# A change to a kernel

A Trainium2 kernel in raw Bass. Each change is traced through the code before it is run; then its result is given, and at the end why.

## The inputs

From the reference program:

~~~python
kernel_name = 'mk_xattn_ffn_d1_seqx_r4_3f722a'
~~~

The reference program's inputs, by name, type and shape:

~~~text
x: float32 [4, 512, 256]
ctx_1024: float32 [4, 512, 256]
L0_xattn_igate_kernel: float32 [768, 8]
L0_xattn_igate_bias: float32 [8]
L0_xattn_fgate_kernel: float32 [768, 8]
L0_xattn_fgate_bias: float32 [8]
L0_ffn_w_router: float32 [256, 32]
L0_ffn_w_gate: float32 [32, 256, 256]
L0_ffn_w_up: float32 [32, 256, 256]
L0_ffn_w_down: float32 [32, 256, 256]
~~~

## The kernel

This version passes the check below. Parts that the changes do not touch are left out, as marked.

~~~python
from contextlib import ExitStack
import concourse.bass as bass
from concourse import mybir
ALU = mybir.AluOpType
ACT = mybir.ActivationFunctionType
F32 = mybir.dt.float32
BF16 = mybir.dt.bfloat16
I32 = mybir.dt.int32
U32 = mybir.dt.uint32
AX_X = mybir.AxisListType.X
P = 128
NEG = -1.0e30
LN_EPS = 1e-5
NORM_EPS = 1e-6
def build(nc, x, ctx_in, ik, ib, fk, fb, w_router, w_gate, w_up, w_down, consts, out):
    B, S, D = x.shape
    NH = ik.shape[1]
    HD = D // NH
    H1 = HD + 1
    CH = S // P
    NT = B * CH
    G = D // P
    HG = P // HD
    E = w_gate.shape[0]
    T = B * S
    C = -(-5 * T // (4 * E))
# ... lines 27 to 32 stand in the diff
    xbuf = nc.dram_tensor("xbuf", [SLOTS, ROW], F32).ap()
    x_t = x.rearrange("b (c p) d -> p (b c) d", p=P)
# ... lines 35 to 37 left out
    with ExitStack() as stack:
        def sb(name, shape, dt=F32):
            return stack.enter_context(nc.sbuf_tensor(name, shape, dt))
        def psum(name, shape, dt=F32):
            return stack.enter_context(nc.psum_tensor(name, shape, dt))
        def sem(name):
            return stack.enter_context(nc.semaphore(name))
        W = sb("W", [P, NSLOT, 3, G, D])
        Wflat = W[:].rearrange("p s m g d -> p s (m g d)")
        rowsX = sb("rowsX", [P, NT, ROW])
        ctxN = sb("ctxN", [P, NT, D])
        qkT = sb("qkT", [P, 2 * G, T])
        qT, kT = qkT[:, 0:G, :], qkT[:, G:2 * G, :]
        decay = sb("decay", [P, 5, NH * P])
        xn = decay[:, 3, :].rearrange("p (n d) -> p n d", d=D)
        st1 = sb("st1", [P, NT, 6])
        mv1 = sb("mv1", [P, NT, 2])
        ve = sb("ve", [P, 4, NH * H1 + CW - H1])
        vp = sb("vp", [P, 2, NH, H1])
        carried = sb("carried", [P, NH, H1])
        hs = sb("hs", [P, 4, NH, H1])
        sq = sb("sq", [P, 2, NH, HD])
        qm = sb("qm", [P, 2, G, HG, P])
        xt = sb("xt", [P, 2, D])
        xtT = sb("xtT", [P, 2, G, P])
# ... lines 63 to 74 stand in the diff
        hotsum = sb("hotsum", [P, E], BF16)
        hotpart = sb("hotpart", [P, E], BF16)
        rsm = sb("rsm", [P, 8, CH])
        slot = sb("slot", [P, NT], U32)
# ... lines 79 to 85 stand in the diff
        xinit = sb("xinit", [P, ROW])
        ident = cst[:, 0:P]
        o = P
        blockmask = cst[:, o:o + G * HG * H1]; o += G * HG * H1
        headrow = cst[:, o:o + P]; o += P
        bgmask = cst[:, o:o + B * G]; o += B * G
# ... lines 92 to 103 stand in the diff
        pool_f = qkT[:].rearrange("p a t -> p (a t)")
        NR = 16
# ... lines 106 to 113 left out
        extT = cut(2 * G * CW).rearrange("p (e g c) -> p e g c", e=2, g=G)
        esil = cut(2 * G * C).rearrange("p (e g c) -> p e g c", e=2, g=G)
        ehT = cut(2 * G * C).rearrange("p (e g c) -> p e g c", e=2, g=G)
        pq = psum("pq", [P, 4, 512])
        pown = psum("pown", [P, 512])
# ... lines 119 to 125 stand in the diff
            return (pmisc if n <= NT - LAG else pq[:, n % 4])[:, 0:G * P]
        def log_ps(n):
            return (pmisc if n <= NT - LAG else pq[:, n % 4])[:, G * P:G * P + CW]
        cnt_ps = pmisc[:, 256 + CW:256 + CW + CH * E]
        x_in = [sem(f"x_in{b}") for b in range(B)]
        c_in = [sem(f"c_in{b}") for b in range(B)]
        cst_in, par_in, par_in2 = sem("cst_in"), sem("par_in"), sem("par_in2")
        w_in = [sem(f"w_in{s}") for s in range(NSLOT)]
        init_set, init_out = sem("init_set"), sem("init_out")
        cstb_set, ones_set = sem("cstb_set"), sem("ones_set")
        ln1_ready, xn_ready, tr1_ready, qk_copied = sem("ln1_ready"), sem("xn_ready"), sem("tr1_ready"), sem("qk_copied")
        rstd1_ready = sem("rstd1_ready")
        gates_done, gates_copied, gatesT_done, gatesT_copied = (
# ... lines 139 to 145 stand in the diff
        mb_raw, mb_ready = sem("mb_raw"), sem("mb_ready")
        ve_ready, vp_ready = sem("ve_ready"), sem("vp_ready")
        scores_done, exp_done, c_ready = sem("scores_done"), sem("exp_done"), sem("c_ready")
        own_done, early_done, state_done, state_ready = (
            sem("own_done"), sem("early_done"), sem("state_done"), sem("state_ready"))
        fresh_ready, carried_ready, hs_ready = sem("fresh_ready"), sem("carried_ready"), sem("hs_ready")
        sq_ready, z_ready, r_ready = sem("sq_ready"), sem("z_ready"), sem("r_ready")
        scaled_ready = sem("scaled_ready")
        norm_step, var_ready, rstd_ready, xt_ready = (
            sem("norm_step"), sem("var_ready"), sem("rstd_ready"), sem("xt_ready"))
        base_ready = sem("base_ready")
# ... lines 157 to 167 left out
        zeros_set, wg_ready = sem("zeros_set"), sem("wg_ready")
# ... lines 169 to 171 left out
        def chunk(n):
            return slice(n * P, (n + 1) * P)
# ... lines 174 to 176 left out
        def chunks_of(u):
            return 2 if u < PAIRS else 1
# ... lines 179 to 189 left out
        def _(sp):
# ... lines 191 to 208 left out
            sp.dma_start(xbuf.rearrange("(p k) r -> p k r", k=k),
                         xinit[:].unsqueeze(1).broadcast_to([P, k, ROW])).then_inc(init_out, 16)
            def load_expert(e):
                s = e % NSLOT
                for m, w in enumerate((w_gate, w_up, w_down)):
                    sp.dma_start(W[:, s, m, :, :], w[e].rearrange("(p g) f -> p g f", g=G)).then_inc(w_in[s], 16)
            for e in range(NSLOT - LATE):
                load_expert(e)
            def store_base(n):
                sp.wait_ge(base_ready, n + 1)
                sp.dma_start(out_t[:, n, :], base[:, n % 2, :]).then_inc(base_out[n % 2], 16)
# ... lines 220 to 226 stand in the diff
                    r = slice(h * HD, (h + 1) * HD)
# ... lines 228 to 243 stand in the diff
                store_base(n)
            def load_rows(q):
                sp.dma_start(erow[0:C, 4 * q % NR:4 * q % NR + 4, :],
                             xbuf[4 * q * C:4 * (q + 1) * C, :].rearrange("(e c) r -> c e r", c=C)
                             ).then_inc(erow_in[q % 4], 16)
            sp.wait_ge(rows_out, 16 * NT)
            for q in range(NR // 4):
                load_rows(q)
            for e in range(E):
# ... lines 253 to 256 left out
                if e + NSLOT < E:
                    sp.wait_ge(e_y, e + 1)
                    load_expert(e + NSLOT)
            for i in range(4):
                sp.wait_ge(e_stored[i], 16 * (E // 4))
        @block.gpsimd
        def _(pool):
            nc.gpsimd.memset(xinit[:], 0.0).then_inc(init_set, 1)
            pool.wait_ge(init_set, 1)
            nc.gpsimd.iota(xinit[:, D + 3:D + 4].bitcast(I32), pattern=[[0, 1]], base=T,
                           channel_multiplier=0).then_inc(init_set, 1)
            nc.gpsimd.iota(rowsX[:, :, D + 3].bitcast(I32), pattern=[[P, NT]], base=0,
# ... lines 269 to 275 stand in the diff
                pool.wait_ge(ln1_ready, b + 1)
                v = mv1[:, b * CH:(b + 1) * CH, 1]
                nc.gpsimd.tensor_tensor(v, v, neghalf[:, 0:CH], ALU.pow).then_inc(rstd1_ready, 1)
            def broadcast_m(n, s):
                b, c = divmod(n, CH)
                pool.wait_ge(m_in[b], 16)
                if n >= 5:
                    pool.wait_ge(own_done, n - 4)
                for signal, count in ((mb_ready, n),
                                      (r_ready, (s - 1) // 2), (rstd_ready, (s - 2) // 2)):
                    if count > 0:
                        pool.wait_ge(signal, count)
                v = decay[:, n % 5, :].rearrange("p (h i) -> p h i", i=P)
                nc.gpsimd.partition_broadcast(v, m_seq[32 * b:32 * b + 1, :, c, :], channels=P).then_inc(mb_raw, 1)
# ... lines 290 to 296 stand in the diff
            broadcast_m(2, 0)
            def scatter_rows(b):
# ... lines 299 to 331 left out
            for e in range(E + 2):
                if e < E:
# ... lines 334 to 336 left out
                    nc.gpsimd.tensor_tensor(ebase[0:C, e % 4, :], erow[0:C, e % NR, 0:D], ext[0:C, e % 2, :],
                                            ALU.add).then_inc(e_base, 1)
# ... lines 339 to 342 left out
                if d >= 0:
                    pool.wait_ge(e_out, d + 1)
                    nc.gpsimd.indirect_dma_start(
                        out=out_rows, out_offset=bass.IndirectOffsetOnAxis(
                            ap=erow[0:C, d % NR, D + 3:D + 4].bitcast(U32), axis=0),
                        in_=eout[0:C, d % 4, :], in_offset=None, bounds_check=T - 1,
# ... lines 349 to 369 stand in the diff
                    act.wait_ge(c_in[n // CH], 16)
                if n >= 4:
                    act.wait_ge(own_done, n - 3)
                    act.wait_ge(vp_ready, n_state(n - 4))
                nc.scalar.copy(ve[:, n % 4, 0:NH * H1].rearrange("p (h d) -> p h d", h=NH)[:, :, 0:HD],
                               ctxN[:, n, :].rearrange("p (h d) -> p h d", h=NH)).then_inc(ve_ready, 1)
# ... lines 376 to 386 stand in the diff
                if 1 <= u <= PAIRS:
                    act.wait_ge(z_ready, u)
                nc.scalar.activation(sq[:, halves(u)], hs[:, sums_of(u), :, 0:HD], ACT.Square,
                                     scale=float(HD) ** -0.5).then_inc(sq_ready, 1)
            def norm_x1(n):
                act.wait_ge(coef_ready, unit_of(n) + 1)
                if n >= 2:
                    act.wait_ge(xtT_done, n - 1)
                nc.scalar.activation(xt[:, n % 2, :], rowsX[:, n, 0:D], ACT.Identity, bias=bcoef[:, n, 1:2],
                                     scale=rowsX[:, n, D + 1:D + 2]).then_inc(xt_ready, 1)
            def copy_x1(n):
# ... lines 398 to 400 left out
                nc.scalar.copy(xtT[:, n % 2], xtT_ps(n).rearrange("p (g t) -> p g t", g=G)).then_inc(xtT_ready, 1)
            def base_rows(n):
# ... lines 403 to 405 left out
                nc.scalar.activation(base[:, n % 2, :], rowsX[:, n, 0:D], ACT.Identity,
                                     bias=bcoef[:, n, 1:2], scale=bcoef[:, n, 0:1]).then_inc(base_ready, 1)
            def copy_logits(n):
# ... lines 409 to 411 left out
                nc.scalar.copy(logits[:, n % CH, :], log_ps(n)[:, 0:E]).then_inc(log_ready, 1)
            def exp_logits(b):
                act.wait_ge(lexp_in, b + 1)
                nc.scalar.activation(lwork[:, 1], lwork[:, 0], ACT.Exp).then_inc(lexp_ready, 1)
# ... lines 416 to 424 stand in the diff
                    norm_x1(s - LAG)
                if s >= LAG + 1:
# ... lines 427 to 459 left out
            for e in range(E):
# ... lines 461 to 463 left out
                nc.scalar.activation(esil[:, e % 2],
                                     pq[:, e % 2, 0:G * CW].rearrange("p (g c) -> p g c", g=G)[:, :, 0:C],
                                     ACT.Silu).then_inc(e_sil, 1)
        @block.tensor
        def _(pe):
# ... lines 469 to 477 stand in the diff
                    pe.wait_ge(c_in[n // CH], 16)
                pe.wait_ge(xn_ready, n + 1)
                if n >= 4:
                    pe.wait_ge(qk_copied, n - 3)
                for i in range(2 * G):
                    src = xn[:, n % 4, i * P:(i + 1) * P] if i < G else ctxN[:, n, (i - G) * P:(i - G + 1) * P]
                    last = nc.tensor.transpose(pq[:, n % 4, i * P:(i + 1) * P], src, ident)
                last.then_inc(tr1_ready, 1)
                if n == 1:
# ... lines 487 to 497 stand in the diff
                    pe.wait_ge(c_ready, n - 1)
                for g in range(G):
                    last = nc.tensor.matmul(pq[:, 2 * (n % 2) + g, :], kT[:, g, chunk(n)],
# ... lines 501 to 518 stand in the diff
                        w = HG * H1
                        last = nc.tensor.matmul(early[:, g * w:(g + 1) * w], qT[:, g, chunk(n)],
                                                state[:, n_state(n - 1) % 2, g, :], start=True, stop=True)
                    last.then_inc(early_done, 1)
                pe.wait_ge(c_ready, n + 1)
                pe.wait_ge(ve_ready, n + 1)
                if n == 0:
                    pe.wait_ge(gates_copied, 1)
                else:
                    pe.wait_ge(hs_ready, n)
                for h in range(NH):
                    last = nc.tensor.matmul(pown[:, h * H1:h * H1 + CW], decay[:, n % 5, h * P:(h + 1) * P],
                                            ve[:, n % 4, h * H1:h * H1 + CW], start=True, stop=True)
                last.then_inc(own_done, 1)
            def state_sum(n):
# ... lines 534 to 540 left out
                for g in range(G):
                    last = nc.tensor.matmul(pstate[:, g * w:(g + 1) * w], ctxN[:, n, g * P:(g + 1) * P],
# ... lines 543 to 545 left out
            def router(n):
# ... lines 547 to 549 left out
                for g in range(G):
                    last = nc.tensor.matmul(log_ps(n), xtT[:, n % 2, g, :], wr[:, g, :], start=(g == 0),
                                            stop=(g == G - 1))
                last.then_inc(log_done, 1)
            def counts(b):
                pe.wait_ge(hot_ready, b + 1)
                for t in range(CH):
                    o_ = cnt_ps[:, t * E:(t + 1) * E]
                    nc.tensor.matmul(o_, ones, hotsum[:], start=True, stop=False)
                    for u in range(t):
                        nc.tensor.matmul(o_, ones, hot[:, b, u, :], start=False, stop=False)
                    last = nc.tensor.matmul(o_, tri, hot[:, b, t, :], start=False, stop=True)
                last.then_inc(cnt_done, 1)
# ... lines 563 to 569 stand in the diff
            for s in range(NT):
                if s >= 1:
# ... lines 572 to 579 left out
                    outputs(s - 1)
                if s >= LAG:
# ... lines 582 to 587 stand in the diff
            n = NT - LAG
            pe.wait_ge(cnt_read, B - 2)
# ... lines 590 to 607 left out
            def e_transpose(e):
# ... lines 609 to 613 left out
                for g in range(G):
                    last = nc.tensor.transpose(bank[:, g * C:(g + 1) * C], v[:, g, :], ident[0:C, 0:C])
                last.then_inc(e_xtT_done, 1)
            def e_gate_up(e):
# ... lines 618 to 623 left out
                for m in range(2):
                    for j in range(G):
                        o_ = pq[:, e % 2, (m * G + j) * CW:(m * G + j + 1) * CW]
                        for g in range(G):
                            w = W[:, s, m, g, :].rearrange("p (m j) -> p j m", j=G)[:, j, :]
                            last = nc.tensor.matmul(o_, w, extT[:, e % 2, g, :], start=(g == 0), stop=(g == G - 1))
                last.then_inc(e_gu, 1)
            def e_down(e):
# ... lines 632 to 634 left out
                for j in range(G):
                    last = nc.tensor.matmul(pq[0:C, 2 + e % 2, 0:D], ehT[:, e % 2, j, :], W[:, e % NSLOT, 2, j, :],
# ... lines 637 to 651 left out
        def _(dve):
# ... lines 653 to 731 stand in the diff
                dve.wait_ge(scores_done, n + 1)
                dve.wait_ge(exp_done, n + 1)
                V.scalar_tensor_tensor(out=decay[:, n % 5, :],
                                       in0=pq[:, 2 * (n % 2):2 * (n % 2) + 2, :].rearrange("p g i -> p (g i)"),
                                       scalar=float(HD) ** -0.5, in1=decay[:, n % 5, :],
                                       op0=ALU.mult, op1=ALU.mult).then_inc(c_ready, 1)
            def combine(n):
                b, c = divmod(n, CH)
                if n >= 4:
# ... lines 741 to 747 stand in the diff
                    dve.wait_ge(carried_ready, n_state(n - 1))
                    dve.wait_ge(own_done, n + 1)
                    V.tensor_tensor(hs[:, n % 4], ow, carried[:], ALU.add).then_inc(hs_ready, 1)
                else:
                    dve.wait_ge(own_done, n + 1)
                    V.tensor_copy(hs[:, n % 4], ow).then_inc(hs_ready, 1)
            def normalizer(u):
                b, c = divmod(first(u), CH)
                dve.wait_ge(hs_ready, first(u) + chunks_of(u))
# ... lines 757 to 763 stand in the diff
                link(V.tensor_reduce(mean_sq, sq[:, halves(u)], AX_X, ALU.add))
                if u >= 2:
                    dve.wait_ge(r_ready, u - 1)
                V.scalar_tensor_tensor(out=small[:, 2 + u % 2, halves(u)], in0=n0, scalar=1e-6, in1=mean_sq,
                                       op0=ALU.mult, op1=ALU.add).then_inc(z_ready, 1)
            links = [0]
            def link(ins):
                links[0] += 1
                ins.then_inc(route_step, 1)
                dve.wait_ge(route_step, links[0])
            def scaled_values(n):
                b, c = divmod(n, CH)
# ... lines 776 to 782 stand in the diff
            def update_state(n):
# ... lines 784 to 800 left out
                for g in range(G):
                    last = V.scalar_tensor_tensor(out=state[:, k % 2, g, :], in0=state[:, (k - 1) % 2, g, :],
# ... lines 803 to 805 left out
            def residual(u):
# ... lines 807 to 816 left out
                for n in ns:
                    last = V.bn_stats(st2[:, n % 2, :], rowsX[:, n, 0:D])
                link(last)
                for n in ns:
                    last = V.bn_aggr(rowsX[:, n, D:D + 2], st2[:, n % 2, :])
# ... lines 822 to 848 left out
            def place(b):
                fm, pos, over, sl = (rsm[:, i, :] for i in range(2, 6))
                dve.wait_ge(cnt_done, b + 1)
                V.tensor_tensor(lwork[:, 3], cnt_ps.rearrange("p (t e) -> p t e", t=CH), hot[:, b],
                                ALU.mult).then_inc(cnt_read, 1)
# ... lines 854 to 856 left out
                link(V.scalar_tensor_tensor(out=sl, in0=fm, scalar=-float(C), in1=pos, op0=ALU.mult, op1=ALU.add))
                link(V.tensor_tensor(sl, sl, over, ALU.add))
                V.tensor_scalar(slot[:, b * CH:(b + 1) * CH], sl, float(E * C), None, ALU.add).then_inc(slot_ready, 1)
                if b + 1 < B:
# ... lines 861 to 873 stand in the diff
                    choose((s - CHOSEN) // CH)
# ... lines 875 to 882 left out
                if s == NT - 1:
# ... lines 884 to 889 stand in the diff
            residual(PAIRS)
# ... lines 891 to 945 left out
def shape_constants(B, D, NH, E):
    import numpy as np
    HD = D // NH
    G, HG, H1 = D // P, P // HD, HD + 1
    R = B * NH
    p = np.arange(P)
    ident = np.eye(P)
# ... lines 953 to 955 left out
    headrow = (r[:, None] % HG == p[None, :] // HD) * 1.0
    bgmask = (r[:, None] // HG == np.arange(B * G)[None, :]) * 1.0
    rev = np.tile(E - np.arange(E), (P, 1))
    before = (p[:, None] < p[None, :]) * 1.0
    return np.concatenate([ident, blockmask, headrow, bgmask, rev, before, np.ones((P, P)),
                           np.full((P, 2 * NH), -0.5)], axis=1).astype(np.float32)
def kernel(**inputs):
# ... lines 963 to 967 left out
    arrays, args = {}, []
    for name in _INS:
        a = _np.ascontiguousarray(inputs[name])
        arrays[f"in_{name}_dram"] = a
        args.append(nc.dram_tensor(f"in_{name}_dram", a.shape, _mybir.dt.from_np(a.dtype), kind="ExternalInput").ap())
# ... lines 973 to 975 left out
    args.append(nc.dram_tensor("in_consts_dram", c.shape, _mybir.dt.from_np(c.dtype), kind="ExternalInput").ap())
    args.append(nc.dram_tensor("out_0_dram", (b, s, d), _mybir.dt.float32, kind="ExternalOutput").ap())
# ... lines 978 to 980 left out
~~~

## The check

Each version is built for the chip and then run in the instruction-level simulator with its race detector on. The run must end, and the outputs must be finite and agree with the reference within bounds. A version can fail by a data race, a semaphore race, a deadlock, NaN or inf, wrong values, a read of memory that it has not written, or a refusal by the build. The simulator fills memory that was never written with NaN and refuses most reads of bytes that still belong to an earlier tile.

## Change 1, to the kernel above

~~~diff
--- before.py
+++ after.py
@@ -27,6 +27,10 @@
     SLOTS = E * C
     ROW = D + 4
     CW = 96
+    HB = B // 2
+    HN = NT // 2
+    RH = HB * NH
+    R = 32
     NSLOT = 11
     LAG = 5
     CHOSEN = LAG + CH + 1
@@ -63,12 +67,13 @@
         base = sb("base", [P, 2, D])
         state = sb("state", [P, 2, G, HG * H1])
         fresh = sb("fresh", [P, G * HG * H1])
-        tok = sb("tok", [P, CH, P])
+        tok = sb("tok", [P, 2, CH, P])
         chdec = sb("chdec", [P, B * G, 2])
         small = sb("small", [P, 6, 2, NH])
         st2 = sb("st2", [P, 2, 6])
         bcoef = sb("bcoef", [P, NT, 2])
-        gsb = sb("gsb", [P, CH * 2 * B * NH])
+        gsb = sb("gsb", [P, CH, 2, R])
+        chsel = sb("chsel", [P, HB * G, 2])
         logits = sb("logits", [P, CH, E])
         lwork = sb("lwork", [P, 4, CH, E])
         hot = sb("hot", [P, B, CH, E], BF16)
@@ -79,7 +84,7 @@
         wg_in = sb("wg_in", [P, 3 * G, 2, NH])
         wg = sb("wg", [P, 2 * G, CW])
         wr = sb("wr", [P, G, CW])
-        bias = sb("bias", [2 * B * NH, 1])
+        bias = sb("bias", [2 * R, 1])
         NC = consts.shape[1]
         cst = sb("cst", [P, NC])
         cstb = sb("cstb", [P, 2 * P], BF16)
@@ -92,12 +97,12 @@
         rev = cst[:, o:o + E]; o += E
         tri_f = cst[:, o:o + 2 * P]; o += 2 * P
         neghalf = cst[:, o:o + 2 * NH]; o += 2 * NH
-        assert o == NC
+        assert o == NC and R == B * NH and S == 2 * D and CH == 4
         tri, ones = cstb[:, 0:P], cstb[:, P:2 * P]
-        R = B * NH
-        gates_sb, logf, cumf, a_row, m_row, one_row = (
+        one_col = tri_f[:, P:P + 1]
+        gates_sb, logf, cumf, a_row, m_row, neg_row = (
             Wflat[:, NSLOT - 2 + i // 3, (i % 3) * S:(i % 3 + 1) * S] for i in range(6))
-        args = hs[:].rearrange("p a h d -> p (a h d)")[:, 0:S]
+        args = xt[:].rearrange("p n d -> p (n d)")
         m_seq = Wflat[:, NSLOT - 5:NSLOT - 2, :].rearrange("p s n -> p (s n)")[:, 0:CH * NH * P].rearrange(
             "p (h c i) -> p h c i", h=NH, c=CH)
         LATE = 5
@@ -119,7 +124,7 @@
         pearly = psum("pearly", [P, 512])
         pstate = psum("pstate", [P, 512])
         pmisc = psum("pmisc", [P, 512])
-        pgate = pown[:, 0:NT * 2 * NH].rearrange("p (b c g h) -> p c g b h", b=B, c=CH, g=2)
+        gate_bank, row_bank, tok_bank, dec_bank = (pown, pmisc), (pearly, pmisc), (pstate, pmisc), (pearly, pmisc)
         own = pown[:, 0:NH * H1]
         early = pearly[:, 0:NH * H1]
         def xtT_ps(n):
@@ -139,7 +144,7 @@
             sem("gates_done"), sem("gates_copied"), sem("gatesT_done"), sem("gatesT_copied"))
         softplus_ready, gate_step, args_ready, exps_ready = (
             sem("softplus_ready"), sem("gate_step"), sem("args_ready"), sem("exps_ready"))
-        act_gate = sem("act_gate")
+        act_gate, stats1_ready, aggr1_ready = sem("act_gate"), sem("stats1_ready"), sem("aggr1_ready")
         m_ready, m_in = sem("m_ready"), [sem(f"m_in{b}") for b in range(B)]
         tokT_done, tok_ready, chsel_ready, chdec_done, chdec_ready = (
             sem("tokT_done"), sem("tok_ready"), sem("chsel_ready"), sem("chdec_done"), sem("chdec_ready"))
@@ -220,7 +225,7 @@
             def spread_queries(n):
                 if n == 0:
                     sp.wait_ge(zeros_set, 2)
-                    sp.wait_ge(qk_copied, NT)
+                sp.wait_ge(qk_copied, n + 1)
                 if n >= 2:
                     sp.wait_ge(scores_done, n - 1)
                 for h in range(HG):
@@ -228,16 +233,21 @@
                     sp.dma_start(qm[r, n % 2, :, h, :], qT[r, :, chunk(n)]).then_inc(qm_in[n % 2], 16)
             spread_queries(0)
             spread_queries(1)
-            sp.wait_ge(m_ready, 1)
-            for b in range(B):
-                sp.dma_start(m_seq[32 * b:32 * b + 1].rearrange("p h c i -> p h (c i)"),
-                             one_row[b * NH:(b + 1) * NH, :]).then_inc(m_in[b], 16)
+            def store_m(f):
+                sp.wait_ge(m_ready, f + 1)
+                for b in range(f * HB, (f + 1) * HB):
+                    r = b % HB * NH
+                    sp.dma_start(m_seq[32 * b:32 * b + 1].rearrange("p h c i -> p h (c i)"),
+                                 neg_row[r:r + NH, :]).then_inc(m_in[b], 16)
+            store_m(0)
             for n in range(2, NT):
                 spread_queries(n)
+                if n == 5:
+                    store_m(1)
                 if n >= 7:
                     store_base(n - 7)
             sp.wait_ge(mb_raw, NT)
-            sp.wait_ge(exps_ready, 1)
+            sp.wait_ge(exps_ready, 2)
             for e in range(NSLOT - LATE, NSLOT):
                 load_expert(e)
             for n in range(NT - 7, NT):
@@ -269,7 +279,6 @@
                            channel_multiplier=1).then_inc(idset, 1)
             nc.gpsimd.memset(wr[:], 0.0).then_inc(zeros_set, 1)
             nc.gpsimd.memset(ve[:], 1.0).then_inc(ones_set, 1)
-            nc.gpsimd.memset(Wflat[0:R, NSLOT - 1, 2 * S:3 * S], 1.0).then_inc(ones_set, 1)
             nc.gpsimd.memset(qm[:], 0.0).then_inc(zeros_set, 1)
             pool.wait_ge(cst_in, 16)
             for b in range(B):
@@ -290,7 +299,7 @@
                 pool.wait_ge(mb_raw, n + 1)
                 nc.gpsimd.affine_select(out=v, in_=v, compare_op=ALU.is_ge, fill=NEG, base=0,
                                         pattern=[[0, NH], [1, P]], channel_multiplier=-1).then_inc(mb_ready, 1)
-            pool.wait_ge(ones_set, 2)
+            pool.wait_ge(ones_set, 1)
             pool.wait_ge(zeros_set, 2)
             broadcast_m(0, 0)
             broadcast_m(1, 0)
@@ -349,21 +358,37 @@
                         oob_is_err=False).then_inc(e_stored[d % 4], 16)
         @block.scalar
         def _(act):
-            for n in range(NT):
+            def copy_qk(n):
                 act.wait_ge(tr1_ready, n + 1)
                 nc.scalar.copy(qkT[:, :, chunk(n)],
                                pq[:, n % 4, :].rearrange("p (a t) -> p a t", t=P)).then_inc(qk_copied, 1)
-            act.wait_ge(gatesT_done, 1)
-            act.wait_ge(par_in2, 16 * (1 + 2 * B))
-            nc.scalar.activation(logf[0:R, :], pearly[R:2 * R, :], ACT.Abs, bias=bias[R:2 * R, 0:1]).then_inc(act_gate, 1)
-            act.wait_ge(act_gate, 1)
-            nc.scalar.activation(logf[0:R, :], logf[0:R, :], ACT.Exp, scale=-1.0).then_inc(act_gate, 1)
-            act.wait_ge(act_gate, 2)
-            nc.scalar.activation(logf[0:R, :], logf[0:R, :], ACT.Ln, bias=1.0).then_inc(softplus_ready, 1)
-            act.wait_ge(args_ready, 1)
-            nc.scalar.activation(args[0:3 * R, :], args[0:3 * R, :], ACT.Exp).then_inc(exps_ready, 1)
-            act.wait_ge(tokT_done, 1)
-            nc.scalar.copy(tok[:], pstate[:].rearrange("p (c r) -> p c r", c=CH)).then_inc(tok_ready, 1)
+            def softplus_exp(f):
+                act.wait_ge(gatesT_done, f + 1)
+                if f == 0:
+                    act.wait_ge(par_in2, 16 * (1 + 2 * B))
+                else:
+                    act.wait_ge(args_ready, 2)
+                nc.scalar.activation(logf[0:R, :], row_bank[f][R:2 * R, :], ACT.Abs,
+                                     bias=bias[R:2 * R, 0:1]).then_inc(act_gate, 1)
+                act.wait_ge(act_gate, 2 * f + 1)
+                nc.scalar.activation(logf[0:R, :], logf[0:R, :], ACT.Exp, scale=-1.0).then_inc(act_gate, 1)
+            def softplus_ln(f):
+                act.wait_ge(act_gate, 2 * f + 2)
+                nc.scalar.activation(logf[0:R, :], logf[0:R, :], ACT.Ln, bias=1.0).then_inc(softplus_ready, 1)
+            def exp_args(f):
+                act.wait_ge(args_ready, 2 * f + 1)
+                nc.scalar.activation(args[0:3 * R, :], args[0:3 * R, :], ACT.Exp).then_inc(exps_ready, 1)
+            def copy_tok(f):
+                act.wait_ge(tokT_done, f + 1)
+                nc.scalar.copy(tok[:, f], tok_bank[f][:].rearrange("p (c r) -> p c r", c=CH)).then_inc(tok_ready, 1)
+            for n in range(NT):
+                copy_qk(n)
+                if n == HN + 1:
+                    softplus_exp(0)
+                if n == HN + 2:
+                    softplus_ln(0)
+            exp_args(0)
+            copy_tok(0)
             act.wait_ge(tok_ready, 1)
             def values(n):
                 if n % CH == 0:
@@ -376,11 +401,14 @@
             act.wait_ge(ones_set, 1)
             def decay_of(n):
                 b, c = divmod(n, CH)
+                if n == HN:
+                    act.wait_ge(tok_ready, 2)
+                f, r0 = n // HN, 3 * R + b % HB * NH
                 act.wait_ge(mb_ready, n + 1)
                 for h in range(NH):
                     v = decay[:, n % 5, h * P:(h + 1) * P]
                     last = nc.scalar.activation(v, v, ACT.Exp,
-                                                bias=tok[:, c, 3 * R + b * NH + h:3 * R + b * NH + h + 1])
+                                                bias=tok[:, f, c, r0 + h:r0 + h + 1])
                 last.then_inc(exp_done, 1)
             def squares(u):
                 act.wait_ge(hs_ready, first(u) + chunks_of(u))
@@ -416,9 +444,15 @@
             values(0)
             values(1)
             decay_of(0)
+            softplus_exp(1)
             for s in range(NT):
                 if s + 1 < NT:
                     decay_of(s + 1)
+                if s == 0:
+                    softplus_ln(1)
+                if s == 4:
+                    exp_args(1)
+                    copy_tok(1)
                 if s + 2 < NT:
                     values(s + 2)
                 if s >= LAG:
@@ -469,9 +503,33 @@
             def gates(n):
                 pe.wait_ge(qk_copied, n + 1)
                 for i in range(2 * G):
-                    last = nc.tensor.matmul(pown[:, n * 2 * NH:n * 2 * NH + CW], qkT[:, i, chunk(n)], wg[:, i, :],
+                    o_ = gate_bank[n // HN][:, n % HN * 2 * NH:n % HN * 2 * NH + CW]
+                    last = nc.tensor.matmul(o_, qkT[:, i, chunk(n)], wg[:, i, :],
                                             start=(i == 0), stop=(i == 2 * G - 1))
                 last.then_inc(gates_done, 1)
+            def gate_rows(f):
+                pe.wait_ge(gates_copied, f + 1)
+                for c in range(CH):
+                    last = nc.tensor.transpose(row_bank[f][0:2 * R, chunk(c)],
+                                               gsb[:, c].rearrange("p g r -> p (g r)"), ident)
+                last.then_inc(gatesT_done, 1)
+            def token_gates(f):
+                pe.wait_ge(exps_ready, f + 1)
+                pe.wait_ge(args_ready, 2 * f + 2)
+                if f == 1:
+                    pe.wait_ge(gatesT_copied, 2)
+                for c in range(CH):
+                    last = nc.tensor.transpose(tok_bank[f][:, chunk(c)], args[:, chunk(c)], ident)
+                last.then_inc(tokT_done, 1)
+            def state_decays(f):
+                pe.wait_ge(chsel_ready, f + 1)
+                if f == 0:
+                    pe.wait_ge(gatesT_copied, 1)
+                else:
+                    pe.wait_ge(tok_ready, 2)
+                nc.tensor.matmul(dec_bank[f][:, 0:2 * HB * G], headrow[R:2 * R, :],
+                                 chsel[R:2 * R].rearrange("p g k -> p (g k)"), start=True,
+                                 stop=True).then_inc(chdec_done, 1)
             pe.wait_ge(cst_in, 16)
             for n in range(NT):
                 if n % CH == 0:
@@ -487,11 +545,9 @@
                     pe.wait_ge(wg_ready, 3)
                 if n >= 1:
                     gates(n - 1)
+                if n == HN + 1:
+                    gate_rows(0)
             gates(NT - 1)
-            pe.wait_ge(gates_copied, 1)
-            for c in range(CH):
-                last = nc.tensor.transpose(pearly[0:2 * R, chunk(c)], gsb[:, c * 2 * R:(c + 1) * 2 * R], ident)
-            last.then_inc(gatesT_done, 1)
             def scores(n):
                 pe.wait_ge(qm_in[n % 2], 16 * HG * (n // 2 + 1))
                 if n >= 2:
@@ -501,18 +557,15 @@
                                             qm[:, n % 2, g].rearrange("p h i -> p (h i)"), start=True, stop=True)
                 last.then_inc(scores_done, 1)
             scores(0)
-            pe.wait_ge(exps_ready, 1)
-            pe.wait_ge(args_ready, 2)
-            for c in range(CH):
-                last = nc.tensor.transpose(pstate[:, chunk(c)], args[:, chunk(c)], ident)
-            last.then_inc(tokT_done, 1)
-            pe.wait_ge(chsel_ready, 1)
-            nc.tensor.matmul(pmisc[:, 0:2 * B * G], headrow[R:2 * R, :], gsb[R:2 * R, 0:2 * B * G],
-                             start=True, stop=True).then_inc(chdec_done, 1)
+            token_gates(0)
+            state_decays(0)
+            gate_rows(1)
             def outputs(n):
                 c = n % CH
                 if c > 0:
                     pe.wait_ge(state_ready, n_state(n - 1))
+                    if n == 1:
+                        pe.wait_ge(chdec_ready, 1)
                     if n_state(n - 1) > 1:
                         pe.wait_ge(carried_ready, n_state(n - 1) - 1)
                     for g in range(G):
@@ -563,7 +616,7 @@
             def transpose_x1(n):
                 pe.wait_ge(xt_ready, n + 1)
                 if n == 0:
-                    pe.wait_ge(chdec_ready, 1)
+                    pe.wait_ge(chdec_ready, 2)
                 for g in range(G):
                     last = nc.tensor.transpose(xtT_ps(n)[:, g * P:(g + 1) * P], xt[:, n % 2, g * P:(g + 1) * P], ident)
                 last.then_inc(xtT_done, 1)
@@ -582,6 +635,9 @@
                     if s > LAG:
                         pe.wait_ge(log_ready, s - LAG)
                     transpose_x1(s - LAG)
+                if s == 4:
+                    token_gates(1)
+                    state_decays(1)
                 if s >= CHOSEN and (s - CHOSEN) % CH == 0:
                     pe.wait_ge(xtT_ready, s - LAG + 1)
                     counts((s - CHOSEN) // CH)
@@ -653,79 +709,116 @@
             V = nc.vector
             V.memset(wg[:], 0.0).then_inc(wg_ready, 1)
             V.memset(hotsum[:], 0.0).then_inc(cstb_set, 1)
-            def xn_of(b):
-                dve.wait_ge(rstd1_ready, b + 1)
-                for n in range(b * CH, (b + 1) * CH):
-                    if n >= 4:
-                        dve.wait_ge(tr1_ready, n - 3)
-                    V.tensor_scalar(xn[:, n % 4, :], rowsX[:, n, 0:D], mv1[:, n, 0:1], mv1[:, n, 1:2],
-                                    ALU.subtract, ALU.mult).then_inc(xn_ready, 1)
-            for b in range(B):
+            V.memset(gsb[:], 0.0).then_inc(cstb_set, 1)
+            def norm_x(n):
+                if n % CH == 0:
+                    dve.wait_ge(rstd1_ready, n // CH + 1)
+                if n >= 4:
+                    dve.wait_ge(tr1_ready, n - 3)
+                V.tensor_scalar(xn[:, n % 4, :], rowsX[:, n, 0:D], mv1[:, n, 0:1], mv1[:, n, 1:2],
+                                ALU.subtract, ALU.mult).then_inc(xn_ready, 1)
+            def stats_x(b):
                 dve.wait_ge(x_in[b], 16)
                 for n in range(b * CH, (b + 1) * CH):
-                    V.bn_stats(st1[:, n, :], rowsX[:, n, 0:D]).then_inc(gate_step, 1)
+                    V.bn_stats(st1[:, n, :], rowsX[:, n, 0:D]).then_inc(stats1_ready, 1)
                 for n in range(b * CH, (b + 1) * CH):
-                    dve.wait_ge(gate_step, CH * 2 * b + b + n - b * CH + 1)
-                    V.bn_aggr(mv1[:, n, :], st1[:, n, :]).then_inc(gate_step, 1)
-                dve.wait_ge(gate_step, b * (2 * CH + 1) + 2 * CH)
+                    dve.wait_ge(stats1_ready, n + 1)
+                    V.bn_aggr(mv1[:, n, :], st1[:, n, :]).then_inc(aggr1_ready, 1)
+                dve.wait_ge(aggr1_ready, (b + 1) * CH)
                 v = mv1[:, b * CH:(b + 1) * CH, 1]
                 V.tensor_scalar(v, v, LN_EPS, None, ALU.add).then_inc(ln1_ready, 1)
-                V.engine_nop().then_inc(gate_step, 1)
-                if b > 1:
-                    xn_of(b - 1)
-                elif b == 0:
-                    xn_of(0)
-                    dve.wait_ge(wg_ready, 1)
-                    dve.wait_ge(par_in, 16 * 2)
-                    wgs = wg[:, :, 0:2 * NH].rearrange("p a (i h) -> p a i h", i=2)
-                    V.tensor_copy(wgs[:, 0:G], wg_in[:, 0:G]).then_inc(wg_ready, 1)
-                    V.tensor_tensor(wgs[:, G:2 * G], wg_in[:, G:2 * G], wg_in[:, 2 * G:3 * G],
-                                    ALU.add).then_inc(wg_ready, 1)
-                    dve.wait_ge(cst_in, 16)
-                    V.tensor_copy(cstb[:], tri_f).then_inc(cstb_set, 1)
-            xn_of(B - 1)
-            gs = [B * (2 * CH + 1)]
+            gs = [0]
             def step(ins):
                 gs[0] += 1
                 ins.then_inc(gate_step, 1)
                 dve.wait_ge(gate_step, gs[0])
-            dve.wait_ge(gates_done, NT)
-            for c in range(CH):
-                last = V.tensor_copy(gsb[:, c * 2 * R:(c + 1) * 2 * R].rearrange("p (g b h) -> p g b h", g=2, b=B),
-                                     pgate[:, c])
-            last.then_inc(gates_copied, 1)
-            dve.wait_ge(act_gate, 1)
-            dve.wait_ge(gatesT_done, 1)
-            dve.wait_ge(par_in2, 16 * (1 + 2 * B))
-            V.tensor_scalar(gates_sb[0:2 * R, :], pearly[0:2 * R, :], bias[:, 0:1], None,
-                            ALU.add).then_inc(gatesT_copied, 1)
-            dve.wait_ge(gatesT_copied, 1)
-            step(V.tensor_scalar(cumf[0:R, :], gates_sb[R:2 * R, :], 0.0, None, ALU.min))
-            dve.wait_ge(softplus_ready, 1)
-            step(V.tensor_tensor(logf[0:R, :], cumf[0:R, :], logf[0:R, :], ALU.subtract))
-            dve.wait_ge(ones_set, 2)
-            step(V.tensor_tensor_scan(cumf[0:R, :], one_row[0:R, :], logf[0:R, :], 0.0, ALU.mult, ALU.add))
-            step(V.tensor_tensor(a_row[0:R, :], gates_sb[0:R, :], cumf[0:R, :], ALU.subtract))
-            step(V.tensor_tensor_scan(m_row[0:R, :], a_row[0:R, :], a_row[0:R, :], -3.0e38, ALU.max, ALU.max))
-            V.tensor_scalar(one_row[0:R, :], m_row[0:R, :], -1.0, None, ALU.mult).then_inc(m_ready, 1)
-            mr = m_row[0:R, :].rearrange("p (c i) -> p c i", c=CH)
-            ar = a_row[0:R, :].rearrange("p (c i) -> p c i", c=CH)
-            ends = mr[:, :, P - 1:P].broadcast_to([R, CH, P])
-            A = args[:].rearrange("p (c i) -> p c i", c=CH)
-            V.tensor_tensor(A[0:R], ar, ends, ALU.subtract)
-            V.memset(A[R:2 * R, 0, :], 0.0)
-            V.tensor_tensor(A[R:2 * R, 1:CH, :], mr[:, 0:CH - 1, P - 1:P].broadcast_to([R, CH - 1, P]), mr[:, 1:CH, :],
-                            ALU.subtract)
-            V.scalar_tensor_tensor(out=args[2 * R:3 * R, :], in0=cumf[0:R, :], scalar=-1.0, in1=m_row[0:R, :],
-                                   op0=ALU.mult, op1=ALU.subtract).then_inc(args_ready, 1)
-            V.tensor_copy(args[3 * R:4 * R, :], a_row[0:R, :]).then_inc(args_ready, 1)
-            dve.wait_ge(exps_ready, 1)
-            sel = gsb[R:2 * R, 0:2 * B * G].rearrange("p (g k) -> p g k", k=2)
-            V.tensor_tensor(sel, bgmask[R:2 * R, :].unsqueeze(2).broadcast_to([R, B * G, 2]),
-                            A[R:2 * R, 1:3, P - 1:P].rearrange("p a b -> p b a").broadcast_to([R, B * G, 2]),
-                            ALU.mult).then_inc(chsel_ready, 1)
-            dve.wait_ge(chdec_done, 1)
-            V.tensor_copy(chdec[:], pmisc[:, 0:2 * B * G].rearrange("p (g k) -> p g k", k=2)).then_inc(chdec_ready, 1)
+            def copy_gates(f):
+                dve.wait_ge(gates_done, (f + 1) * HN)
+                if f == 0:
+                    dve.wait_ge(cstb_set, 2)
+                else:
+                    dve.wait_ge(gatesT_done, 1)
+                pgate = gate_bank[f][:, 0:HN * 2 * NH].rearrange("p (b c g h) -> p c g b h", b=HB, c=CH, g=2)
+                for c in range(CH):
+                    last = V.tensor_copy(gsb[:, c, :, 0:RH].rearrange("p g (b h) -> p g b h", b=HB), pgate[:, c])
+                last.then_inc(gates_copied, 1)
+            def add_bias(f):
+                dve.wait_ge(act_gate, 2 * f + 1)
+                dve.wait_ge(gatesT_done, f + 1)
+                dve.wait_ge(par_in2, 16 * (1 + 2 * B))
+                V.tensor_scalar(gates_sb[0:2 * R, :], row_bank[f][0:2 * R, :], bias[:, 0:1], None,
+                                ALU.add).then_inc(gatesT_copied, 1)
+                dve.wait_ge(gatesT_copied, f + 1)
+                step(V.tensor_scalar(cumf[0:R, :], gates_sb[R:2 * R, :], 0.0, None, ALU.min))
+            def sum_log_forget(f):
+                dve.wait_ge(softplus_ready, f + 1)
+                step(V.tensor_tensor(logf[0:R, :], cumf[0:R, :], logf[0:R, :], ALU.subtract))
+                step(V.tensor_tensor_scan(cumf[0:R, :], one_col[0:R, :].broadcast_to([R, S]), logf[0:R, :], 0.0,
+                                          ALU.mult, ALU.add))
+            def running_max(f):
+                step(V.tensor_tensor(a_row[0:R, :], gates_sb[0:R, :], cumf[0:R, :], ALU.subtract))
+                step(V.tensor_tensor_scan(m_row[0:R, :], a_row[0:R, :], a_row[0:R, :], -3.0e38, ALU.max, ALU.max))
+                if f == 1:
+                    for b in range(HB):
+                        dve.wait_ge(m_in[b], 16)
+                V.tensor_scalar(neg_row[0:R, :], m_row[0:R, :], -1.0, None, ALU.mult).then_inc(m_ready, 1)
+            A = args.rearrange("p (c i) -> p c i", c=CH)
+            def exp_arguments(f):
+                if f == 1:
+                    dve.wait_ge(tokT_done, 1)
+                mr = m_row[0:R, :].rearrange("p (c i) -> p c i", c=CH)
+                ar = a_row[0:R, :].rearrange("p (c i) -> p c i", c=CH)
+                ends = mr[:, :, P - 1:P].broadcast_to([R, CH, P])
+                V.tensor_tensor(A[0:R], ar, ends, ALU.subtract)
+                V.memset(A[R:2 * R, 0, :], 0.0)
+                V.tensor_tensor(A[R:2 * R, 1:CH, :], mr[:, 0:CH - 1, P - 1:P].broadcast_to([R, CH - 1, P]),
+                                mr[:, 1:CH, :], ALU.subtract)
+                V.scalar_tensor_tensor(out=args[2 * R:3 * R, :], in0=cumf[0:R, :], scalar=-1.0, in1=m_row[0:R, :],
+                                       op0=ALU.mult, op1=ALU.subtract).then_inc(args_ready, 1)
+                V.tensor_copy(args[3 * R:4 * R, :], a_row[0:R, :]).then_inc(args_ready, 1)
+            def select_decays(f):
+                dve.wait_ge(exps_ready, f + 1)
+                if f == 1:
+                    dve.wait_ge(chdec_done, 1)
+                V.tensor_tensor(chsel[R:2 * R], bgmask[R:2 * R, 0:HB * G].unsqueeze(2).broadcast_to([R, HB * G, 2]),
+                                A[R:2 * R, 1:3, P - 1:P].rearrange("p a b -> p b a").broadcast_to([R, HB * G, 2]),
+                                ALU.mult).then_inc(chsel_ready, 1)
+            def copy_decays(f):
+                dve.wait_ge(chdec_done, f + 1)
+                V.tensor_copy(chdec[:, f * HB * G:(f + 1) * HB * G],
+                              dec_bank[f][:, 0:2 * HB * G].rearrange("p (g k) -> p g k", k=2)).then_inc(chdec_ready, 1)
+            stats_x(0)
+            for n in range(CH):
+                norm_x(n)
+            dve.wait_ge(wg_ready, 1)
+            dve.wait_ge(par_in, 16 * 2)
+            wgs = wg[:, :, 0:2 * NH].rearrange("p a (i h) -> p a i h", i=2)
+            V.tensor_copy(wgs[:, 0:G], wg_in[:, 0:G]).then_inc(wg_ready, 1)
+            V.tensor_tensor(wgs[:, G:2 * G], wg_in[:, G:2 * G], wg_in[:, 2 * G:3 * G], ALU.add).then_inc(wg_ready, 1)
+            dve.wait_ge(cst_in, 16)
+            V.tensor_copy(cstb[:], tri_f).then_inc(cstb_set, 1)
+            stats_x(1)
+            for n in range(CH, 2 * CH):
+                norm_x(n)
+                if n == CH + 1:
+                    stats_x(2)
+            norm_x(HN)
+            stats_x(3)
+            norm_x(HN + 1)
+            copy_gates(0)
+            norm_x(HN + 2)
+            add_bias(0)
+            norm_x(HN + 3)
+            sum_log_forget(0)
+            norm_x(HN + 4)
+            norm_x(HN + 5)
+            running_max(0)
+            norm_x(HN + 6)
+            exp_arguments(0)
+            norm_x(HN + 7)
+            select_decays(0)
+            copy_gates(1)
+            copy_decays(0)
             dve.wait_ge(tok_ready, 1)
             dve.wait_ge(chdec_ready, 1)
             def decay_scores(n):
@@ -741,7 +834,7 @@
                     dve.wait_ge(norm_step, n // 2 - 1)
                 ow = own.rearrange("p (h d) -> p h d", h=NH)
                 if c > 0:
-                    w = tok[:, c, R + b * NH:R + (b + 1) * NH].unsqueeze(2).broadcast_to([P, NH, H1])
+                    w = tok[:, b // HB, c, R + b % HB * NH:R + (b % HB + 1) * NH].unsqueeze(2).broadcast_to([P, NH, H1])
                     dve.wait_ge(early_done, n_state(n - 1))
                     V.tensor_tensor(carried[:], early.rearrange("p (h d) -> p h d", h=NH), w,
                                     ALU.mult).then_inc(carried_ready, 1)
@@ -757,7 +850,8 @@
                 total = hs[:, sums_of(u), :, HD]
                 n0, mean_sq = small[:, 0, halves(u)], small[:, 1, halves(u)]
                 link(V.scalar_tensor_tensor(out=n0, in0=total, scalar=-1.0, in1=total, op0=ALU.mult, op1=ALU.max))
-                link(V.tensor_tensor(n0, n0, tok[:, c:c + chunks_of(u), 2 * R + b * NH:2 * R + (b + 1) * NH], ALU.max))
+                link(V.tensor_tensor(n0, n0, tok[:, b // HB, c:c + chunks_of(u), 2 * R + b % HB * NH:2 * R + (b % HB + 1) * NH],
+                                     ALU.max))
                 link(V.tensor_scalar(n0, n0, NORM_EPS, None, ALU.add))
                 link(V.tensor_tensor(n0, n0, n0, ALU.mult))
                 dve.wait_ge(sq_ready, u + 1)
@@ -776,7 +870,7 @@
                 dve.wait_ge(ve_ready, n + 1)
                 if n_state(n) > 2:
                     dve.wait_ge(state_done, n_state(n) - 2)
-                w = tok[:, c, b * NH:(b + 1) * NH].unsqueeze(2).broadcast_to([P, NH, H1])
+                w = tok[:, b // HB, c, b % HB * NH:(b % HB + 1) * NH].unsqueeze(2).broadcast_to([P, NH, H1])
                 V.tensor_tensor(vp[:, n_state(n) % 2],
                                         ve[:, n % 4, 0:NH * H1].rearrange("p (h d) -> p h d", h=NH), w,
                                         ALU.mult).then_inc(vp_ready, 1)
@@ -861,13 +955,16 @@
                     with nc.allow_low_precision(reason="counts up to 16 are exact in bfloat16"):
                         link(V.tensor_reduce(hotpart[:], hot[:, b].rearrange("p t e -> p e t"), AX_X, ALU.add))
                     link(V.tensor_tensor(hotsum[:], hotsum[:], hotpart[:], ALU.add))
-            dve.wait_ge(cstb_set, 2)
+            dve.wait_ge(cstb_set, 3)
             scaled_values(0)
             for s in range(NT):
                 if s > CHOSEN and (s - CHOSEN - 1) % CH == 0:
                     gate_of((s - CHOSEN - 1) // CH)
                     place((s - CHOSEN - 1) // CH)
                 decay_scores(s)
+                if s + 1 == HN:
+                    dve.wait_ge(tok_ready, 2)
+                    dve.wait_ge(chdec_ready, 2)
                 if s + 1 < NT and (s + 1) % CH < CH - 1:
                     scaled_values(s + 1)
                 if s >= CHOSEN and (s - CHOSEN) % CH == 0:
@@ -884,6 +981,17 @@
                     normalizer(PAIRS)
                 if s % 2 == 1 and s >= 3:
                     residual((s - 3) // 2)
+                if s == 0:
+                    add_bias(1)
+                if s == 1:
+                    sum_log_forget(1)
+                if s == 2:
+                    running_max(1)
+                if s == 3:
+                    exp_arguments(1)
+                if s == 4:
+                    select_decays(1)
+                    copy_decays(1)
             combine(NT - 1)
             normalizer(PAIRS + 1)
             norm_coefs(PAIRS - 1)
~~~

### Trace

Step 1, the hunks in order.
- Shapes: adds HB, HN, RH and R = 32; tok gains a half axis; gsb becomes [P, CH, 2, R]; chsel is new.
- Aliases: `args` moves from hs to xt, one_row becomes neg_row, and one_col is a column of cst.
- Banks: gate pown/pmisc, row pearly/pmisc, tok pstate/pmisc, dec pearly/pmisc.
- Semaphores: stats1_ready and aggr1_ready are new. gate_step is restarted for `step`.
- SP: spread_queries waits on qk_copied n + 1; `store_m(0)` comes before the loop and `store_m(1)` at n == 5; the expert loads wait on exps_ready 2.
- Pool: the ones memset of Wflat goes; the ones_set wait drops to 1.
- ACT, PE, DVE: the gate chain runs twice. Half 0 sits inside the layer-norm phase and half 1 inside steps s = 0 to 4.

Step 2, numbers. `m_seq[32 * b:32 * b + 1]` must fit 128 partitions, and HB = B // 2 must cover B, so B = 4 fits with NH = 8. CH = 4 gives NT = 16, HN = 8, HB = 2, RH = 16, S = 512, D = 256, G = 2. The decay buffer is [P, 5, 1024], and xt has 512 columns, so args fits it exactly.

Step 3, layout. gsb flattens to g*32 + r, and the transpose gives 64 rows. Rows 16 to 31 of each gate are zeros from `V.memset(gsb[:], 0.0)`, which `dve.wait_ge(cstb_set, 2)` covers. That count needs the hotsum and gsb memsets or the later cstb copy; all are on DVE, and the copy comes third. Bias repeats per batch, so half 1 may use rows 0 to 15. The tok columns `R + b % HB * NH` agree with args rows 32 to 63. Values look right.

Step 4, one_col. It is `tri_f[:, P:P + 1]`, the first column of the ones block, loaded under cst_in, which DVE waits on before the cstb copy. The scan reads it as [R, 512] with step 0, starting at partition 0 like logf. That closes it.

Step 5, PSUM. row_bank 0 is pearly. `add_bias(0)` waits on act_gate 1, so ACT's Abs read is over, and state_decays(0) waits on gatesT_copied 1. The early matmul for n = 1 waits on chdec_ready 1. On pmisc, gates 8 to 15 are copied before gates_copied reaches 2, gate_rows(1) follows, then token_gates(1) after gatesT_copied 2, then state_decays(1) after tok_ready 2, then transpose_x1(0) after chdec_ready 2. Each handover of a bank has a wait.

Step 6, could the front phase deadlock? PE at n = 9 runs gate_rows(0), needing gates_copied 1. DVE runs copy_gates(0) after norm_x(9), and gates_done 8 comes from gates(7), issued at n = 8. ACT's softplus_exp(0) comes after copy_qk(9). DVE's select_decays(0) needs exps_ready 1, which follows copy_qk(15) and therefore norm_x(15), already issued. gates_copied 2 comes before copy_decays(0), as PE's gate_rows(1) needs it only after state_decays(0). There is no cycle.

Step 7, half 1 in the loop. add_bias(1) at s = 0 needs act_gate 3, from ACT's softplus_exp(1) before its loop; that waits on args_ready 2, already counted. running_max(1) at s = 2 waits on m_in[0] and m_in[1] before overwriting neg_row. store_m(1) follows spread_queries(5), which needs scores_done 4. PE reaches that without half 1. No hang shows.

Step 8, who else owns the bytes that the early half touches? `xn = decay[:, 3, :]`: the normalized rows live in decay slot 3. DVE writes it with `V.tensor_scalar(xn[:, n % 4, :], ...)` up to n = 15, and PE reads it in the transposes up to n = 15. Pool writes the same slot in broadcast_m(3): `v = decay[:, n % 5, :]`, all 1024 columns.

Which waits does broadcast_m(3) hold? `pool.wait_ge(m_in[b], 16)` for b = 0; own_done only when n >= 5; mb_ready 3, raised by Pool itself; r_ready and rstd_ready only for positive counts, none at s = 0.

Step 9, what did m_in[0] imply before? The removed `dve.wait_ge(gates_done, NT)` stood before m_ready, so all 16 transposes were over. Now the DVE order is norm_x(12), norm_x(13), running_max(0), norm_x(14), exp_arguments(0), norm_x(15). m_ready reaches 1 in running_max(0). SP's store_m(0) needs only m_ready 1 after spread_queries(0) and (1), which now wait on qk_copied 1 and 2 rather than NT. So m_in[0] can reach 16 while norm_x(14) and norm_x(15) have yet to write xn slots 2 and 3, and while PE still reads xn for chunks such as 13, 14 and 15.

Step 10, does anything else hold Pool back? Its preamble now waits on `ones_set, 1` and `zeros_set, 2`, neither tied to tr1_ready. Broadcasts 0, 1 and 2 go to slots 0 to 2, which is harmless. The call for n = 3 is in left-out lines. Its s cannot be read, but the three prior calls and own_done n - 4 at n = 5 suggest n = s + 3, so n = 3 falls at s = 0. No changed line adds a wait there, and the old code needed none. The architecture overview in the Trainium skill says engines are parallel and that access to the same memory without a semaphore is a real hazard. Nothing printed orders this write with norm_x(14), norm_x(15) and their transposes.

Step 11, args in xt. select_decays(1), at the end of DVE's s = 4, reads args columns 255 and 383 on partitions 32 to 63. ACT's norm_x1(0) at s = 5 writes xt[:, 0], columns 0 to 255, waiting only on coef_ready 1. ACT's earlier `tokT_done` 2 wait covers PE's reads of args, not this DVE read. Whether coef_ready 1 comes before select_decays(1) depends on a left-out norm_coefs call; a place at s = 4 would make this a second unordered pair.

Step 12, weighing. Layout, banks and waits otherwise hold. The earliest fault is the Pool broadcast for n = 3 into decay slot 3, overlapping the last xn writes and transposes; the race on xt is later and less certain. Wrong decay values could result as well, but the detector would meet the unordered accesses first. The forecast is a data race. The remaining doubt is a left-out Pool wait ahead of broadcast_m(3).

Verdict before the run: it fails with a data race (chance of passing: 12 in 100).

### Result

The version failed with a data race.

~~~text
RaceCondition: Single-core race (core 0)
WRITE(decay) without proper synchronization with prior op READ(decay) which is PE instruction #97, but this WRITE is only synchronized with PE instructions through #84.
Prior Instruction I-1514 :  PE Matmult wait:S[qk_copied]>=9 out=[dt.float32@pq_set:[[2048, 128], [1, 128]]] in=[dt.float32@cst_set:[[832, 128], [1, 128]], dt.float32@decay_set+3072:[[5120, 128], [1, 128]]] start_tensor_calc=True stop_tensor_calc=True is_transpose=True tile_size=(128, 128) tile_position=(0, 0) 
Current Instruction I-398 :  PL PartitionBroadcast wait:S[mb_ready]>=3 out=[dt.float32@decay_set+3072:[[5120, 128], [1, 1024]]] in=[dt.float32@W_set+9600:[[16896, 1], [512, 8], [1, 128]]] isa_opcode=240 verify=True op_name=PartitionBroadcast _channels=128  update:S[mb_raw]++1
~~~

## Trying a fix

Steps 8 to 10 found it. PE #97 is chunk 12's first transpose, reading xn at decay_set+3072; the Pool write there is synchronized only through #84, chunk 10's last transpose. Pool needs tr1_ready NT. Step 11's pair on xt likewise lacks a chsel_ready wait.

~~~diff
--- before.py
+++ after.py
@@ -289,4 +289,6 @@
                 b, c = divmod(n, CH)
                 pool.wait_ge(m_in[b], 16)
+                if n == 3:
+                    pool.wait_ge(tr1_ready, NT)
                 if n >= 5:
                     pool.wait_ge(own_done, n - 4)
@@ -418,4 +420,6 @@
                                      scale=float(HD) ** -0.5).then_inc(sq_ready, 1)
             def norm_x1(n):
+                if n == 0:
+                    act.wait_ge(chsel_ready, 2)
                 act.wait_ge(coef_ready, unit_of(n) + 1)
                 if n >= 2:
~~~

tr1_ready reaches 16 only after every xn write and transpose, and the front phase needs nothing from Pool's fourth broadcast, so that wait should not close a cycle. The chsel_ready wait keeps norm_x1(0) behind select_decays(1), whose needs ACT meets by s = 4. The remaining risk is left-out code: a squares call placed later than expected, or another overlap that this race hid. Chance of passing: 82 in 100.

The patched version passed the check.

In the run the race detector found no unordered access; the patched version was not run on a chip. The `tr1_ready` wait cures the reported race, giving up any overlap of `broadcast_m(3)` with the last transposes. The `chsel_ready` wait was not tested alone. Whether `coef_ready` 1 can precede `select_decays(1)` rests on left-out lines, so it stays open whether that pair was a race and whether its wait is needed. The change's early half 0 stays.

## Why change 1 failed

The deciding rule, that engines run in parallel and unsynchronized access to the same memory is a hazard, is in the Trainium skill's architecture overview. Before the change, `dve.wait_ge(gates_done, NT)` ahead of `m_ready` and SP's `qk_copied, NT` kept Pool's write behind the transposes. By the instruction count chunk 11 was uncovered too. A chip could transpose overwritten rows or lose the broadcast values: harm, depending on timing.

The trace in hindsight. Steps 8 to 10 decided it. Step 1 is inexact in placing all of half 1 inside steps s = 0 to 4: its gate matmuls, `copy_gates(1)`, `gate_rows(1)` and `softplus_exp(1)` stand before the loops. One detail of step 7 is false: PE does not reach `scores_done` 4 without half 1, since `scores(3)` waits on `c_ready` 2 from `decay_scores(1)`, which DVE runs after `add_bias(1)`. That part of half 1 needs `gate_rows(1)` and `softplus_exp(1)`, which PE and ACT issue before their loops, so the finding of no hang stands. Step 10 guessed the place of the `broadcast_m(3)` call from left-out lines; the message confirms the call and settles that no left-out wait covered chunk 12's transposes. Step 11's second pair rested on a left-out `norm_coefs` call and was not run to a report. The patched version orders that pair with `act.wait_ge(chsel_ready, 2)`.

To carry over. When a phase is split so that a later stage starts early, list every buffer alias live in the old phase, such as `xn` inside `decay`, and, where a removed all-chunks wait kept their last use ahead of the reuse of the bytes, check that something still orders the two.
